# A change to a kernel

A Trainium2 kernel in raw Bass. Each change is traced through the code before it is run; then its result is given, and at the end why.

## The inputs

From the reference program:

~~~python
kernel_name = 'mk_gnn_preln_d2_gnn_r64_4d40ad'
~~~

The reference program's inputs, by name, type and shape:

~~~text
x: float32 [100000, 64]
src: int32 [25000]
dst: int32 [25000]
edge_attr_8: float32 [25000, 8]
L0_gnn_Wq: float32 [64, 64]
L0_gnn_Wk: float32 [64, 64]
L0_gnn_Wv: float32 [64, 64]
L1_gnn_W1l: float32 [64, 128]
L1_gnn_b1: float32 [128]
L1_gnn_W1r: float32 [64, 128]
L1_gnn_W2l: float32 [128, 64]
L1_gnn_b2: float32 [64]
L1_gnn_W2r: float32 [128, 64]
~~~

## The kernel

This version passes the check below. Parts that the changes do not touch are left out, as marked.

~~~python
import concourse.bass as bass
from concourse import mybir
from contextlib import ExitStack
import math
N, E, D, HEADS, HID = 100000, 25000, 64, 4, 128
HD = D // HEADS
P = 128
COLS = -(-E // P)
TILES = 4
ROUNDS = COLS // TILES
W = D + HEADS
PAD_KEY = N + TILES * P
WHOLE = P - 16
TABLE = -(-(PAD_KEY + 1) // (ROUNDS * P // 4)) * (ROUNDS * P // 4)
EPS = 1e-5
ROWS = 16
CHUNK = P * ROWS
FULL = N // CHUNK
TAIL = (N - FULL * CHUNK) // ROWS
TAIL_WHOLE = TAIL // 16 * 16
PAST = (FULL + 1) * CHUNK
NB = 4
LEAD = 3
EARLY = range(NB, 2 * NB + 1)
LATE = 3 * NB
THIN, BARE = 4, 2
RING = 2 * NB
LEADS = [3 + e // 16 for e in range(ROUNDS)]
ZW = TABLE * W // (ROUNDS * P)
ZA = TABLE * D // (ROUNDS * P)
assert COLS == ROUNDS * TILES and FULL + 1 == ROUNDS and FULL * CHUNK + TAIL * ROWS == N and (FULL + 1) * CHUNK <= TABLE
assert TABLE * W % (ROUNDS * P) == 0 == TABLE * D % (ROUNDS * P)
LO = 256
HI = (N - 1) // LO + 1
HIST_TILES = 10
HIST_ROUNDS = -(-COLS // HIST_TILES)
FIND_TILES = 7
FIND_FROM = HIST_ROUNDS + 1
FINDS = COLS // FIND_TILES
assert FINDS * FIND_TILES == COLS and FIND_FROM + FINDS <= ROUNDS
R8 = 8
UNITS = 2 * (FULL + 1)
DIRECT = 24
PLACES = 14
KEPT = ROUNDS - 1 + PLACES
LAST = UNITS - DIRECT - KEPT
NX = 12
V_ROWS = R8 - 3
X_AHEAD = 6
AHEAD = 26
ALIKE, MORE = 6, 16
EDGE_AT = [DIRECT - 2 + e + max(e - ALIKE, 0) * MORE // (ROUNDS - 1 - ALIKE) for e in range(ROUNDS)]
assert DIRECT % 2 == KEPT % 2 == LAST % 2 == NX % 2 == PLACES % 2 == 0 and LAST <= NX and len(set(EDGE_AT)) == ROUNDS
def pieces(j):
    return j * (j + 1) // 2 * P
def gnn_kernel(nc, x, src, dst, Wq, Wk, Wv, W1l, b1, W1r, W2l, b2, W2r, out):
    fp32, bf16, i32 = mybir.dt.float32, mybir.dt.bfloat16, mybir.dt.int32
    ALU, ACT, AX = mybir.AluOpType, mybir.ActivationFunctionType, mybir.AxisListType
    V, A, T = nc.vector, nc.scalar, nc.tensor
    ctx = ExitStack()
    with ctx:
        def sb(name, shape, dt=fp32):
            return ctx.enter_context(nc.sbuf_tensor(name, shape, dt))
        def pb(name, shape, dt=fp32):
            return ctx.enter_context(nc.psum_tensor(name, shape, dt))
        def sem(name):
            return ctx.enter_context(nc.semaphore(name))
        def two(make, name, *shape):
            return [make(f"{name}{n}", *shape) for n in range(2)]
        def ring(make, name, *shape):
            return [make(f"{name}{n}", *shape) for n in range(NB)]
        att_sums = nc.dram_tensor("att_sums", [TABLE, W], fp32).ap()
        agg_sums = nc.dram_tensor("agg_sums", [TABLE, D], fp32).ap()
        x1_dram = nc.dram_tensor("x1_dram", [TABLE, D], fp32).ap()
        key_dram = nc.dram_tensor("key_dram", [2 * COLS, P], fp32).ap()
        lo_dram = nc.dram_tensor("lo_dram", [COLS, P], bf16).ap()
# ... lines 77 to 79 left out
        def place(*shape):
            nonlocal taken
            n = math.prod(shape)
            taken += n
            assert taken <= PLACES * R8 * D
            names = "abc"[:len(shape)]
            return places[:, taken - n:taken].rearrange(f"p ({' '.join(names)}) -> p {' '.join(names)}", **dict(zip(names, shape))) \
                if len(shape) > 1 else places[:, taken - n:taken]
# ... lines 88 to 148 left out
        keyT = free[:, at:at + 4 * P].rearrange("p (a w) -> p a w", a=4)
# ... lines 150 to 166 left out
        mean2 = sb("mean2", [P, ROWS])
        diff = sb("diff", [P, ROWS])
        ssq = sb("ssq", [P, ROWS])
        ssq2 = sb("ssq2", [P, ROWS])
        logv = sb("logv", [P, ROWS])
        rstd = sb("rstd", [P, ROWS])
        shift = sb("shift", [P, R8])
        both_r = two(sb, "both_r", [P, TILES])
        half_r = two(sb, "half_r", [P, TILES])
        weight = sb("weight", [P, TILES, HEADS])
        x_pair = [t[:].rearrange("p (j e d) -> p j e d", e=2, d=D) for t in got]
        att_got = [t[:, 0:TILES * W].rearrange("p (t w) -> p t w", w=W) for t in got]
        catT = two(sb, "catT", [P, 4 * P])
        gT = two(sb, "gT", [P, 4 * P])
        h_mid, h_pair = (t[:].rearrange("p (j e d) -> p j e d", e=2, d=D) for t in gT)
        x_mid = [t[:, :, 0, :] for t in (h_mid, h_pair)]
        hT = catT[0]
        att = sb("att", [P, TILES, HEADS])
        att_c = sb("att_c", [P, TILES, HEADS])
        z_inv = sb("z_inv", [P, TILES, HEADS])
        parts = sb("parts", [P, 3, TILES * D])
        h_e = [parts[:, n].rearrange("p (t d) -> p t d", d=D) for n in range(2)]
        upper = parts[:].rearrange("p k c -> p (k c)").bitcast(bf16).rearrange("p (k c two) -> p k c two", k=3, two=2)[:, :, :, 1]
        upper_of = upper.rearrange("p k (t d) -> p t k d", d=D)
        zn = sb("zn", [P, ROWS, HEADS])
        area = sb("area", [P, (NX + 2 * NB) * R8 * D])
        assert NB * ROWS * (D + W) <= (NX + 2 * NB) * R8 * D
        xb = [area[:, n * ROWS * D:(n + 1) * ROWS * D].rearrange("p (r d) -> p r d", d=D) for n in range(NB)]
        tb = [area[:, NB * ROWS * D + n * ROWS * W:NB * ROWS * D + (n + 1) * ROWS * W].rearrange("p (r w) -> p r w", w=W) for n in range(NB)]
        HALF = R8 * D
        xa = [area[:, n * HALF:(n + 1) * HALF].rearrange("p (r d) -> p r d", d=D) for n in range(NX)]
        cat = [area[:, (NX + 2 * n) * HALF:(NX + 2 * n + 2) * HALF].rearrange("p (r e d) -> p r e d", e=2, d=D) for n in range(NB)]
        bank = pb("bank", [P, 8, 512])
        HT, SUMS = bank[:, 1, :], [bank[:, 4, :], bank[:, 5, :]]
        QKV = bank[:, 2:4, 0:6 * D].rearrange("p a (t w) -> p a t w", t=2)
        HIST, KEYS_T = bank[:, 6:8, :], bank[:, 6, :]
        CATT, G = bank[:, 0:2, :], [bank[:, 2, :], bank[:, 3, :]]
        UPTO, N_ATT, E_ATT = bank[:, 0, :], bank[:, 2:4, :].rearrange("p a (r d) -> p (a r) d", d=D), bank[:, 6, 0:TILES * D].rearrange("p (t d) -> p t d", d=D)
        MSG, Y = bank[:, 4, 0:TILES * D], [bank[:, 6, :], bank[:, 7, :]]
        AT = (0, 3, 1, 2)
        PARTS = bank[:, 4:6, :].rearrange("p a w -> p (a w)")[:, TILES * D:]
        s_w, s_keys = sem("weights_in"), sem("edges_in")
        s_fill, s_mask, s_ones = sem("filled"), sem("masks_made"), sem("constants_set")
        s_plain, s_upto = sem("masks_filled"), sem("upto_in_psum")
        s_z0, s_z1, s_out = sem("att_sums_zeroed"), sem("agg_sums_zeroed"), sem("out_begun")
        x_rows_ready = sem("x_rows_ready")
        s_b2, s_b2all = sem("b2_ready"), sem("b2_repeated")
        v_step, a_step = sem("vector_step"), sem("scalar_step")
        parts_ready, partsT, partsT_copied, parts_out = sem("parts_ready"), sem("partsT_done"), sem("partsT_copied"), sem("parts_stored")
        low_ready, high_ready, hist_done = sem("low_ready"), sem("high_ready"), sem("hist_done")
        hist_copied, hist_split = sem("hist_copied"), sem("hist_split")
        lo_row_in = two(sem, "lo_row_in")
        lowT_ready, find_done, found_read = sem("lowT_ready"), sem("find_done"), sem("found_read")
        key_flat, key_rows_out = sem("keys_flat"), sem("key_rows_stored")
        key_row_in = two(sem, "key_row_in")
        same_done, sum_done = sem("same_done"), sem("sum_done")
        sums_ready, row_ready = sem("sums_ready"), sem("sum_row_ready")
        scattered, round_begun = sem("scattered"), sem("round_begun")
        waits_met = sem("waits_met")
        got_early = [sem(f"got_x_early{n}") for n in range(len(EARLY))]
        got_x, got_att, got_agg = ring(sem, "got_x"), ring(sem, "got_att"), two(sem, "got_agg")
        agg_here = sem("agg_batches_here")
        mean_ready, ssq_ready, rstd_ready = sem("mean_ready"), sem("ssq_ready"), sem("rstd_ready")
        h_ready, hT_done, hT_copied = sem("h_ready"), sem("hT_done"), sem("hT_copied")
        qkv_done, q_copied, att_ready, exp_ready = sem("qkv_done"), sem("q_copied"), sem("att_ready"), sem("exp_ready")
        vals_ready, kept_x, kept_h = sem("vals_ready"), sem("kept_x"), sem("kept_h")
        xm_ready, he_ready = sem("x_centred"), sem("h_edge_ready")
        loaded = [sem(f"chunk_loaded{n}") for n in range(NB)]
        stored = [sem(f"chunk_stored{n}") for n in range(NB)]
        x1_ready = sem("x1_ready")
        x1_in = [sem(f"x1_in{n}") for n in range(NX)]
        agg_in = ring(sem, "agg_in")
        direct_out = [sem(f"direct_stored{n}") for n in range(NX)]
        shift_ready, rest_ready, cat_ready, y_read, msg_ready = sem("shift_ready"), sem("rest_of_cat_ready"), sem("cat_ready"), sem("y_read"), sem("messages_ready")
        catT_done, catT_copied, g_done, g_ready, w2_done = sem("catT_done"), sem("catT_copied"), sem("g_done"), sem("g_ready"), sem("w2_done")
        kept_out = sem("kept_added")
        last_out = [sem(f"last_added{n}") for n in range(NX // 2)]
        def chunk_of(t):
            return t[0:FULL * CHUNK, :].rearrange("(c p r) w -> c p (r w)", p=P, r=ROWS), \
                t[FULL * CHUNK:N, :].rearrange("(p r) w -> p (r w)", r=ROWS)
        def all_chunks_of(t):
            return t[0:(FULL + 1) * CHUNK, :].rearrange("(c p r) w -> c p (r w)", p=P, r=ROWS)
        def unit_of(t, u):
            return all_chunks_of(t)[u // 2][:, u % 2 * R8 * D:(u % 2 + 1) * R8 * D]
        def kept_at(t, n):
            if t < PLACES:
                return places[:, t * R8 * D:(t + n) * R8 * D]
            return big[:, (t - PLACES) * R8 * D:(t - PLACES + n) * R8 * D]
        def bcast(col, inner):
            return col.unsqueeze(len(col.shape)).broadcast_to([*col.shape, inner])
        def pair_of(i):
            if i in EARLY:
                return x_early[i - NB], got_early[i - NB], 128
            elsewhere = len([e for e in EARLY if e < i and e % NB == i % NB])
            return x_pair[i % NB], got_x[i % NB], (i // NB + 1 - elsewhere) * 128
        def hist_tiles(i):
            return range(HIST_TILES * i, min(HIST_TILES * (i + 1), COLS))
        def node_group(s, q):
            return 2 * s + len([a for a in EDGE_AT if a < s]) + q
        def edge_group(e):
            return 2 * (EDGE_AT[e] + 1) + e
        def edge_behind(s):
            return EDGE_AT.index(s) if s in EDGE_AT else None
        def key_row_of(b):
            flat = key_dram.rearrange("c p -> (c p)")[b * TILES * P:(b + 1) * TILES * P]
            return flat.rearrange("(a n) -> a n", a=1).broadcast_to([P, TILES * P])
        ALL = UNITS
        SAGE, OUT = ROUNDS, 2 * ROUNDS
        block = ctx.enter_context(nc.Block())
        @block.sync
        def _(sp):
            last = E - (P - 1) * COLS
            flat = src_key[:].rearrange("p a b -> p (a b)")
            sp.wait_ge(s_fill, 1)
            for a, z in ((0, WHOLE), (WHOLE, P - 1)):
                sp.dma_start(flat[a:z, :], src[a * COLS:z * COLS].rearrange("(p c) -> p c", c=COLS)).then_inc(s_keys, 16)
            sp.dma_start(flat[P - 1:P, 0:last], src[(P - 1) * COLS:E].rearrange("(p c) -> p c", p=1)).then_inc(s_keys, 16)
            sp.wait_ge(s_fill, 3)
            for to, of in ((wqkv[0:D, 0:D], Wq), (wqkv[D:P, D:2 * D], Wk), (wqkv[D:P, 2 * D:3 * D], Wv),
                           (w1[0:D, :], W1l), (w1[D:P, :], W1r), (w2l[:, :], W2l), (w2r[:, :], W2r),
                           (b1c[:, :], b1.rearrange("(p a) -> p a", a=1)),
                           (b2f[:, :], b2.rearrange("(a n) -> a n", a=1).broadcast_to([3, D])),
                           (b2w, b2.rearrange("(a n) -> a n", a=1).broadcast_to([P, D]))):
                sp.dma_start(to, of).then_inc(s_w, 16)
            sp.wait_ge(s_fill, 4)
            att_flat, agg_flat = (t.rearrange("n w -> (n w)").rearrange("(c p f) -> c p f", c=ROUNDS, p=P)
                                  for t in (att_sums, agg_sums))
            with sp.Fori(0, ROUNDS) as c:
                sp.dma_start(att_flat[c], zeros).then_inc(s_z0, 16)
            sp.wait_ge(partsT_copied, 2)
            sp.dma_start(lo_dram[0:P, :], loT[:, 0, :]).then_inc(parts_out, 16)
            sp.dma_start(lo_dram[P:COLS, :], loT[2 * P - COLS:P, 1, :]).then_inc(parts_out, 16)
            def load_lo_row(r):
                if r == 0:
                    sp.wait_ge(hist_done, HIST_ROUNDS)
                    sp.wait_ge(parts_out, 32)
                if r >= 2:
                    sp.wait_ge(lowT_ready, r - 1)
                w = FIND_TILES * P
                row = lo_dram.rearrange("c p -> (c p)")[r * w:(r + 1) * w].rearrange("(a n) -> a n", a=1)
                sp.dma_start(lo_row[r % 2], row.broadcast_to([P, w])).then_inc(lo_row_in[r % 2], 16)
            sp.dma_start(out[PAST:TABLE, :].rearrange("(p r) w -> p (r w)", r=ROWS - 2), zeros[0:(TABLE - PAST) // (ROWS - 2), 0:(ROWS - 2) * D]).then_inc(s_out, 16)
            sp.wait_ge(s_b2all, 1)
            begun = DIRECT
            for c in range(ROUNDS):
                sp.wait_ge(h_ready, min(c, ROUNDS - LEAD) + 1)
                sp.dma_start(agg_flat[c], zeros[:, 0:ZA]).then_inc(s_z1, 16)
                if 0 <= c - FIND_FROM + 1 < FINDS:
                    load_lo_row(c - FIND_FROM + 1)
                for u in range(begun, DIRECT + (UNITS - DIRECT) * (c + 1) // ROUNDS):
                    sp.dma_start(unit_of(out, u), b2all).then_inc(s_out, 16)
                    begun = u + 1
            assert begun == UNITS
            x_chunks, x_t = chunk_of(x)
            att_chunks, x1_chunks = all_chunks_of(att_sums), all_chunks_of(x1_dram)
            def flat(tile):
                return tile.rearrange("p r w -> p (r w)")
            def load_x(c):
                if c == 0:
                    for a, z in ((0, TAIL_WHOLE), (TAIL_WHOLE, TAIL)):
                        sp.dma_start(flat(xb[0][a:z]), x_t[a:z, :]).then_inc(loaded[0], 16)
                else:
                    sp.dma_start(flat(xb[c % NB]), x_chunks[c - 1]).then_inc(loaded[c % NB], 16)
            def load_sums(c):
                sp.dma_start(flat(tb[c % NB]), att_chunks[c - 1 if c else FULL]).then_inc(loaded[c % NB], 16)
            sp.wait_ge(s_ones, 4)
            for c in range(NB - 1):
                load_x(c)
            sp.wait_ge(scattered, 64 * SAGE)
            for c in range(NB - 1):
                load_sums(c)
            for c in range(ROUNDS):
                if c + NB - 1 < ROUNDS:
                    if c:
                        sp.wait_ge(stored[(c - 1) % NB], ((c - 1) // NB + 1) * 16)
                    load_x(c + NB - 1)
                    load_sums(c + NB - 1)
                sp.wait_ge(x1_ready, c + 1)
                sp.dma_start(x1_chunks[c - 1 if c else FULL], flat(xb[c % NB])).then_inc(stored[c % NB], 16)
            for n in range(NB):
                sp.wait_ge(stored[n], 16 * len(range(n, ROUNDS, NB)))
            def load_x1(s):
                if s >= NX:
                    if s - NX < DIRECT:
                        sp.wait_ge(direct_out[s % NX], 16 * (s // NX))
                    else:
                        sp.wait_ge(y_read, s - NX + 1)
                sp.dma_start(xa[s % NX].rearrange("p r d -> p (r d)"), unit_of(x1_dram, s)).then_inc(x1_in[s % NX], 16)
            def load_agg(s):
                if s >= NB:
                    sp.wait_ge(catT_done, node_group(s - NB, 1) + 1)
                sp.dma_start(cat[s % NB][:, :, 0, :], unit_of(agg_sums, s).rearrange("p (r d) -> p r d", d=D)).then_inc(agg_in[s % NB], 16)
            def load_key_row(i):
                b = OUT + i
                sp.wait_ge(same_done, b - 1)
                sp.dma_start(key_row[b % 2][:], key_row_of(SAGE + i)).then_inc(key_row_in[b % 2], 16)
            def store_direct(s):
                sp.wait_ge(y_read, s + 1)
                sp.dma_start(unit_of(out, s), xa[s % NX].rearrange("p r d -> p (r d)")).then_inc(direct_out[s % NX], 16)
# ... lines 366 to 386 left out
            for n in range(NX // 2):
                sp.wait_ge(last_out[n], 16 * len([s for s in range(DIRECT + KEPT, ALL) if s % NX == 2 * n]))
            sp.wait_ge(s_out, 16 * (UNITS + 1 - DIRECT))
        @block.gpsimd
        def _(pool):
            G_ = nc.gpsimd
            G_.memset(src_key[:], PAD_KEY).then_inc(s_fill, 1)
            G_.memset(dst_key[:], PAD_KEY).then_inc(s_fill, 1)
            G_.memset(wqkv[:], 0.0).then_inc(s_fill, 1)
            G_.memset(zeros, 0.0).then_inc(s_fill, 1)
# ... lines 397 to 407 left out
            def after_waits():
                pool.sem_inc(waits_met, 1)
            def gather(to, table, row, s):
                pool.indirect_dma_start(out=to, out_offset=None, in_=table,
                                        in_offset=bass.IndirectOffsetOnAxis(ap=row, axis=0)).then_inc(s, 16)
            def scatter(b, table, row_of, values, begun=waits_met):
                pool.wait_ge(sums_ready, b + 1)
                if b < OUT:
                    pool.wait_ge(row_ready, b + 1)
                if b:
                    pool.wait_ge(scattered, 64 * b)
                pool.sem_inc(begun, 1)
                for j in range(TILES):
                    pool.indirect_dma_start(out=table, out_offset=bass.IndirectOffsetOnAxis(ap=row_of(j), axis=0),
                                            in_=values[:, j, :], in_offset=None, compute_op=ALU.add).then_inc(scattered, 16)
            def scatter_att(i):
                scatter(i, att_sums, lambda j: sum_row[i % NB][:, j:j + 1], sums[i % NB][:].rearrange("p (t w) -> p t w", w=W))
            def scatter_agg(i):
                scatter(SAGE + i, agg_sums, lambda j: dst_row[:, i, j:j + 1],
                        sums[(SAGE + i) % NB][:, 0:TILES * D].rearrange("p (t d) -> p t d", d=D))
            def scatter_out(i):
                scatter(OUT + i, out, lambda n: dst_row[:, i, AT[n]:AT[n] + 1],
                        lead[i % RING].rearrange("p (t d) -> p t d", d=D), round_begun)
            def gather_x(i, those=range(2 * TILES)):
                to, landed, _ = pair_of(i)
                for n in those:
                    j, end = n // 2, n % 2
                    c = end * TILES + j
                    gather(to[:, j, end, :], x, x_rows[:, i, c:c + 1], landed)
# ... lines 437 to 445 left out
            for i in range(EARLY.stop + 1, LATE + 1):
                for those in (range(0, 3), range(3, 6), range(6, 8)):
# ... lines 448 to 450 left out
                    done += 1
            assert done == LATE + 1 - LEAD
            for i in range(LATE + 1, ROUNDS):
                pool.wait_ge(h_ready, i - NB + 1)
                pool.wait_ge(kept_x, i - NB + 1)
                after_waits()
                gather_x(i)
                scatter_att(i - LEAD)
            for i in range(ROUNDS - LEAD, ROUNDS):
                scatter_att(i)
            pool.wait_ge(scattered, 64 * SAGE)
            pool.wait_ge(s_z1, 16 * ROUNDS)
            def gather_att(i, those=range(TILES)):
                if i >= NB and 0 in those:
                    pool.wait_ge(he_ready, i - NB + 1)
                after_waits()
                for j in those:
                    gather(att_got[i % NB][:, j, :], att_sums, src_key[:, i, j:j + 1], got_att[i % NB])
            for i in range(ROUNDS - THIN):
                gather_att(i)
                if i >= NB:
                    scatter_agg(i - NB)
            late = [(i, a) for i in range(ROUNDS - THIN, ROUNDS) for a in range(2)]
            for r in range(THIN + NB):
                for i, a in late[len(late) * r // (THIN + NB - BARE):len(late) * (r + 1) // (THIN + NB - BARE)]:
                    gather_att(i, range(2 * a, 2 * a + 2))
                scatter_agg(ROUNDS - THIN - NB + r)
            def gather_agg(b, j):
                gather(cat_e[:, b, j, 0, :], agg_sums, src_key[:, b, j:j + 1], got_agg[b % 2])
            def agg_batch_here(b):
                pool.wait_ge(got_agg[b % 2], 64 * (b // 2 + 1))
                pool.sem_inc(agg_here, 1)
            pool.wait_ge(scattered, 64 * OUT)
            for b in range(AHEAD):
                for j in range(TILES):
# ... lines 486 to 488 left out
            for n in range(NX):
                pool.wait_ge(direct_out[n], 16 * len(range(n, DIRECT, NX)))
            pool.wait_ge(s_out, 16 * (UNITS + 1 - DIRECT))
            for i in range(ROUNDS):
                b = AHEAD + i // 2
                if i % 2 and b - 1 < ROUNDS:
                    agg_batch_here(b - 1)
                scatter_out(i)
                if b < ROUNDS:
                    for j in (0, 1) if i % 2 == 0 else (2, 3):
                        gather_agg(b, j)
            out16 = out.rearrange("(n r) w -> n (r w)", r=ROWS)
            def add(c, of, s):
                pool.indirect_dma_start(out=out16, out_offset=bass.IndirectOffsetOnAxis(ap=chunk_row[:, c:c + 1], axis=0),
                                        in_=of, in_offset=None, compute_op=ALU.add).then_inc(s, 16)
            pool.wait_ge(s_mask, 6)
            pool.wait_ge(scattered, 64 * (OUT + ROUNDS))
# ... lines 506 to 518 left out
        def _(dve):
            steps = 0
            def mark(ins):
                nonlocal steps
                ins.then_inc(v_step, 1)
                steps += 1
                return steps
            def link(ins):
                dve.wait_ge(v_step, mark(ins))
            V.memset(eps[:], EPS).then_inc(s_ones, 1)
            V.memset(ones3[:], 1.0).then_inc(s_ones, 1)
            V.memset(xb[0], 0.0).then_inc(s_ones, 1)
            V.memset(tb[0], 0.0).then_inc(s_ones, 1)
            dve.wait_ge(s_keys, 96)
            dve.wait_ge(s_mask, 6)
            for n, key in enumerate((src_key, dst_key)):
                one = slice(n * TILES, (n + 1) * TILES)
                half = keys_f[:, n * ROUNDS:(n + 1) * ROUNDS]
                V.tensor_scalar(x_rows[:, 0:ROUNDS, one], key[:], float(N - 1), None, ALU.min).then_inc(x_rows_ready, 1)
                V.tensor_copy(half[:, :, 0:TILES], key[:])
                link(V.tensor_tensor(half[:, :, TILES:], spare[:], key[:], ALU.subtract))
            V.tensor_copy(UPTO, upto[:]).then_inc(s_upto, 1)
            V.tensor_copy(cnt_inv[:], src_key[:])
            V.tensor_copy(cnt_sq[:], dst_key[:]).then_inc(key_flat, 1)
            flat_key = dst_key[:].rearrange("p a b -> p (a b)")
            link(V.tensor_scalar(part_i[:], flat_key, LO - 1, None, ALU.bitwise_and))
            link(V.tensor_copy(lo_f[:], part_i[:]))
            link(V.tensor_scalar(part_i[:], flat_key, 8, None, ALU.logical_shift_right))
            V.tensor_copy(lane[:], lane_i[:])
            V.tensor_copy(count_f, count_i)
            link(V.tensor_copy(hi_f[:], part_i[:]))
            V.tensor_scalar(hi_half[:], hi_f[:], 0.5, None, ALU.add).then_inc(parts_ready, 1)
            dve.wait_ge(s_w, 16 * 10)
            V.tensor_copy(b2all.rearrange("p (r d) -> p r d", d=D), b2w.unsqueeze(1).broadcast_to([P, R8, D])).then_inc(s_b2all, 1)
            link(V.tensor_copy(b2part[:, 0, :], b2f[:]))
            link(V.tensor_tensor(b2rest[:, 0, :], b2f[:], b2part[:, 0, :], ALU.subtract))
            link(V.tensor_copy(b2part[:, 1, :], b2rest[:, 0, :]))
            link(V.tensor_tensor(b2rest[:, 1, :], b2rest[:, 0, :], b2part[:, 1, :], ALU.subtract))
            link(V.tensor_copy(b2part[:, 2, :], b2rest[:, 1, :]))
            link(V.tensor_scalar(b2sel[:], b2part[:, 0, :], ident[0:3, 0:1], None, ALU.mult))
            for n in (1, 2):
                link(V.scalar_tensor_tensor(out=b2sel[:], in0=b2part[:, n, :], scalar=ident[0:3, n:n + 1], in1=b2sel[:],
                                            op0=ALU.mult, op1=ALU.add))
            V.tensor_copy(b2rows[:], b2sel[:].unsqueeze(1).broadcast_to([3, R8, D])).then_inc(s_b2, 1)
            def compare(b):
                dve.wait_ge(key_row_in[b % 2], 16 * (b // 2 + 1))
                dve.wait_ge(s_upto, 1)
                if b >= 2:
                    dve.wait_ge(sum_done, b - 1)
                for j in range(TILES):
                    w = (j + 1) * P
                    ins = V.scalar_tensor_tensor(out=same[b % 2][:, pieces(j):pieces(j + 1)], in0=key_row[b % 2][:, 0:w],
                                                 scalar=keys_f[:, b, j:j + 1], in1=UPTO[:, (TILES - 1 - j) * P:],
                                                 op0=ALU.is_equal, op1=ALU.mult, accum_out=count[:, j:j + 1])
                ins.then_inc(same_done, 1)
            def target(b):
                dve.wait_ge(same_done, b + 1)
                if SAGE > b >= NB:
                    dve.wait_ge(scattered, 64 * (b - NB + 1))
                key = keys_f[:, b, :]
                link(V.scalar_tensor_tensor(out=pushed[:], in0=count[:], scalar=1.0, in1=key[:, TILES:], op0=ALU.is_gt, op1=ALU.mult))
                to = sum_row[b % NB][:] if b < SAGE else dst_row[:, b - SAGE, :]
                V.tensor_tensor(to, pushed[:], key[:, 0:TILES], ALU.add).then_inc(row_ready, 1)
            def deviations(of, n, negative=False):
                for r in range(n):
# ... lines 584 to 586 left out
                if negative:
                    V.scalar_tensor_tensor(out=mean2[:, 0:n], in0=even[:, :, 1], scalar=-1.0, in1=odd[:, :, 1],
                                           op0=ALU.mult, op1=ALU.subtract).then_inc(mean_ready, 1)
                else:
                    V.tensor_tensor(mean2[:, 0:n], even[:, :, 1], odd[:, :, 1], ALU.add)
                landed = mark(V.tensor_tensor(diff[:, 0:n], even[:, :, 1], odd[:, :, 1], ALU.subtract))
# ... lines 593 to 595 left out
            def statistics(of, n, negative=False):
                deviations(of, n, negative)
                V.tensor_tensor(ssq[:, 0:n], ssq2[:, 0:n], diff[:, 0:n], ALU.add).then_inc(ssq_ready, 1)
            def centre(of, to, n):
                return V.scalar_tensor_tensor(out=to, in0=bcast(mean2[:, 0:n], D), scalar=-0.5, in1=of, op0=ALU.mult, op1=ALU.add)
            def scaled(of, to, n):
                return V.scalar_tensor_tensor(out=to, in0=of, scalar=0.0, in1=bcast(rstd[:, 0:n], D), op0=ALU.max, op1=ALU.mult)
            def by_head(t):
                return t.rearrange("p t (h d) -> p t h d", h=HEADS)
            def scores(i):
                dve.wait_ge(qkv_done, i + 1)
                dve.wait_ge(q_copied, i + 1)
                link(V.tensor_tensor(qk[:].rearrange("p (a t) d -> p a t d", a=2), QKV[:, :, :, D:2 * D],
                                     q_sb[:].rearrange("p (a t) d -> p a t d", a=2), ALU.mult))
                link(V.reduce_sum(att[:], by_head(qk[:]), axis=AX.X))
                link(V.tensor_tensor(att[:], att[:], bcast(both_r[i % 2][:], HEADS), ALU.mult))
                V.tensor_scalar(att_c[:], att[:], 10.0, -10.0, ALU.min, ALU.max).then_inc(att_ready, 1)
            def weighted(i):
                dve.wait_ge(exp_ready, i + 1)
                link(V.tensor_tensor(weight[:], vals[i % 2][:, :, D:W], bcast(half_r[i % 2][:], HEADS), ALU.mult))
                for a in range(2):
                    tiles = slice(2 * a, 2 * a + 2)
                    ins = V.tensor_tensor(by_head(vals[i % 2][:, tiles, 0:D]), by_head(QKV[:, a, :, 2 * D:3 * D]),
                                          bcast(weight[:, tiles, :], HD), ALU.mult)
                ins.then_inc(vals_ready, 1)
            def low_bytes(i):
                if i >= 2:
                    dve.wait_ge(hist_done, i - 1)
                for t, c in enumerate(hist_tiles(i)):
                    ins = V.tensor_scalar(low[i % 2][:, t, :], count_f[:, 0:LO], lo_f[:, c:c + 1], None, ALU.is_equal)
                ins.then_inc(low_ready, 1)
            def split_hist():
                dve.wait_ge(hist_copied, 1)
                link(V.tensor_tensor(hist_d, hist_f[:, :, 0:HI], hist_f[:, :, 1:HI + 1], ALU.subtract))
                link(V.tensor_copy(hist_hi, hist_d))
                V.tensor_tensor(hist_lo, hist_d, hist_hi, ALU.subtract).then_inc(hist_split, 1)
            def transposed_low(r):
                dve.wait_ge(lo_row_in[r % 2], 16 * (r // 2 + 1))
                if r >= 2:
                    dve.wait_ge(find_done, FIND_TILES * (r - 1))
                for h in range(2):
                    ins = V.tensor_scalar(lowT[r % 2][:, h, :], lo_row[r % 2], lane[:, h:h + 1], None, ALU.is_equal)
                ins.then_inc(lowT_ready, 1)
            def find(r, those):
                if not 0 <= r < FINDS:
                    return
                for c in (FIND_TILES * r + t for t in those):
                    dve.wait_ge(find_done, c + 1)
                    if c >= 2:
                        dve.wait_ge(found_read, c - 1)
                    V.scalar_tensor_tensor(out=found[c % 2], in0=count_f[:, 0:HI], scalar=hi_f[:, c:c + 1],
                                           in1=HIST[:, c % 2, 0:HI], op0=ALU.is_equal, op1=ALU.mult,
                                           accum_out=cnt[:].rearrange("p i t -> p (i t)")[:, c:c + 1]).then_inc(found_read, 1)
            for i in range(ROUNDS):
# ... lines 650 to 660 left out
                ends = rstd[:, 0:2 * TILES].rearrange("p (j e) -> p j e", e=2)
                V.scalar_tensor_tensor(out=both_r[i % 2][:], in0=ends[:, :, 0], scalar=0.25, in1=ends[:, :, 1], op0=ALU.mult, op1=ALU.mult)
                V.tensor_scalar(half_r[i % 2][:], ends[:, :, 1], 0.5, None, ALU.mult)
                if i:
                    weighted(i - 1)
                target(i)
                if i < HIST_ROUNDS:
                    low_bytes(i)
                if i == HIST_ROUNDS:
                    split_hist()
                if 0 <= i - FIND_FROM + 1 < FINDS:
                    transposed_low(i - FIND_FROM + 1)
            scores(ROUNDS - 1)
            weighted(ROUNDS - 1)
            dve.wait_ge(found_read, COLS)
            link(V.tensor_scalar(cnt[:], cnt[:], 1.0, None, ALU.max))
            V.tensor_tensor(cnt_sq[:], cnt[:], cnt[:], ALU.mult)
            link(V.reciprocal(cnt_inv[:], cnt[:]))
            dve.wait_ge(kept_x, ROUNDS)
            for i in range(ROUNDS):
                n, b = i % NB, SAGE + i
                sums_e, sums_n = att_got[n], tb[n]
                dve.wait_ge(got_att[n], (i // NB + 1) * 64)
                e_sum = mark(V.tensor_scalar(z_inv[:], sums_e[:, :, D:W], 1e-8, None, ALU.add))
                dve.wait_ge(loaded[n], (i // NB + 1) * 32 + (16 if n == 0 else 0))
                n_sum = mark(V.tensor_scalar(zn[:], sums_n[:, :, D:W], 1e-8, None, ALU.add))
                dve.wait_ge(v_step, e_sum)
                e_inv = mark(V.reciprocal(z_inv[:], z_inv[:]))
                dve.wait_ge(v_step, n_sum)
                n_inv = mark(V.reciprocal(zn[:], zn[:]))
                dve.wait_ge(v_step, e_inv)
                e_mul = mark(V.tensor_tensor(by_head(E_ATT), by_head(sums_e[:, :, 0:D]), bcast(z_inv[:], HD), ALU.mult))
                dve.wait_ge(v_step, n_inv)
                n_mul = mark(V.tensor_tensor(by_head(N_ATT), by_head(sums_n[:, :, 0:D]), bcast(zn[:], HD), ALU.mult))
                dve.wait_ge(v_step, e_mul)
                e_add = mark(V.tensor_tensor(x1_e[:], E_ATT, edge[:, i], ALU.add))
                dve.wait_ge(v_step, n_mul)
                V.tensor_tensor(xb[n], xb[n], N_ATT, ALU.add).then_inc(x1_ready, 1)
                dve.wait_ge(v_step, e_add)
                dve.wait_ge(rstd_ready, b)
                deviations(x1_e[:], TILES)
                link(V.scalar_tensor_tensor(out=ssq[:, 0:TILES], in0=ssq2[:, 0:TILES], scalar=D * EPS, in1=diff[:, 0:TILES], op0=ALU.add, op1=ALU.add))
                V.tensor_tensor(ssq[:, TILES:2 * TILES], ssq[:, 0:TILES], cnt_sq[:, i, :], ALU.mult).then_inc(ssq_ready, 1)
                if i >= 2:
                    dve.wait_ge(kept_h, i - 1)
                centre(x1_e[:], x_mid[i % 2], TILES).then_inc(xm_ready, 1)
                compare(b)
                target(b)
            def node_statistics(s):
                dve.wait_ge(x1_in[s % NX], 16 * (s // NX + 1))
                dve.wait_ge(rstd_ready, OUT + s)
                statistics(xa[s % NX], R8, True)
            def node_norm(s):
# ... lines 714 to 716 left out
                V.scalar_tensor_tensor(out=shift[:], in0=mean2[:, 0:R8], scalar=0.5, in1=rstd[:, 0:R8],
                                       op0=ALU.mult, op1=ALU.mult).then_inc(shift_ready, 1)
                dve.wait_ge(shift_ready, s + 1)
                if s >= NB:
# ... lines 721 to 724 left out
            def output(s):
                dve.wait_ge(w2_done, node_group(s, 1) + 1)
                own = xa[s % NX]
                to = kept_at(s - DIRECT, 1).rearrange("p (r d) -> p r d", d=D) if DIRECT <= s < DIRECT + KEPT else own
                V.tensor_tensor(to, own, Y[s % 2].rearrange("p (r d) -> p r d", d=D), ALU.add).then_inc(y_read, 1)
            def equal(i):
                b = OUT + i
                dve.wait_ge(key_row_in[b % 2], 16 * (b // 2 + 1))
                dve.wait_ge(sum_done, b - 1)
                for j in range(TILES):
                    ins = V.tensor_scalar(same16[b % 2][:, pieces(j):pieces(j + 1)], key_row[b % 2][:, 0:(j + 1) * P],
                                          keys_f[:, SAGE + i, j:j + 1], None, ALU.is_equal)
                ins.then_inc(same_done, 1)
            def message(i):
                dve.wait_ge(w2_done, edge_group(i) + 1)
                if i:
                    dve.wait_ge(sum_done, OUT + i)
                link(V.tensor_tensor(parts[:, 0].rearrange("p (t d) -> p t d", d=D), MSG.rearrange("p (t d) -> p t d", d=D),
                                     bcast(cnt_inv[:, i, :], D), ALU.mult))
                link(V.tensor_tensor(parts[:, 1], parts[:, 0], upper[:, 0], ALU.subtract))
                V.tensor_tensor(parts[:, 2], parts[:, 1], upper[:, 1], ALU.subtract).then_inc(msg_ready, 1)
            def total(i):
                b = OUT + i
                dve.wait_ge(sum_done, b + 1)
                dve.wait_ge(scattered, 64 * (OUT + max(i - RING + 1, 0)))
                V.reduce_sum(lead[i % RING].rearrange("p (t d) -> p t d", d=D),
                             PARTS.rearrange("p (t k d) -> p t d k", k=3, d=D), axis=AX.X).then_inc(sums_ready, 1)
# ... lines 752 to 775 left out
        def _(act):
            steps = 0
            def load_key_row(b):
                if b >= 2:
                    act.wait_ge(same_done, b - 1)
                A.dma_start(key_row[b % 2][:], key_row_of(b)).then_inc(key_row_in[b % 2], 16)
            def rsqrt(n, r, bias):
                nonlocal steps
                act.wait_ge(ssq_ready, r + 1)
                A.activation(logv[:, 0:n], ssq[:, 0:n], ACT.Ln, bias=bias, scale=1.0 / D).then_inc(a_step, 1)
                steps += 1
                act.wait_ge(a_step, steps)
                A.activation(rstd[:, 0:n], logv[:, 0:n], ACT.Exp, scale=-0.5).then_inc(rstd_ready, 1)
            def copy_sums(b, of, width):
                act.wait_ge(sum_done, b + 1)
                if b >= NB:
                    act.wait_ge(scattered, 64 * (b - NB + 1))
                A.copy(sums[b % NB][:, 0:TILES * width], of[:, 0:TILES * width]).then_inc(sums_ready, 1)
# ... lines 794 to 796 left out
            for a, z in ((0, WHOLE), (WHOLE, P - 1)):
                A.dma_start(flat[a:z, :], dst[a * COLS:z * COLS].rearrange("(p c) -> p c", c=COLS)).then_inc(s_keys, 16)
            A.dma_start(flat[P - 1:P, 0:last], dst[(P - 1) * COLS:E].rearrange("(p c) -> p c", p=1)).then_inc(s_keys, 16)
            A.preload_act_table_set("natural_log_exp_and_others")
            act.wait_ge(s_ones, 4)
            act.wait_ge(s_w, 16 * 10)
            act.wait_ge(partsT, 1)
            A.copy(keyT, KEYS_T.rearrange("p (a w) -> p a w", a=4)).then_inc(a_step, 1)
            steps += 1
            act.wait_ge(a_step, steps)
            for n in range(2):
                A.dma_start(key_dram[n * COLS:n * COLS + P, :], keyT[:, 2 * n, :]).then_inc(key_rows_out, 16)
                A.dma_start(key_dram[n * COLS + P:(n + 1) * COLS, :], keyT[2 * P - COLS:P, 2 * n + 1, :]).then_inc(key_rows_out, 16)
            A.copy(loT, HIST[:, 1, 0:2 * P].rearrange("p (a w) -> p a w", a=2)).then_inc(partsT_copied, 2)
            act.wait_ge(key_rows_out, 64)
            load_key_row(0)
            load_key_row(1)
            def q_and_exp(i):
                act.wait_ge(qkv_done, i + 1)
                if i:
                    act.wait_ge(att_ready, i)
                A.copy(q_sb[:].rearrange("p (a t) d -> p a t d", a=2), QKV[:, :, :, 0:D]).then_inc(q_copied, 1)
                act.wait_ge(att_ready, i + 1)
                if i >= 2:
                    act.wait_ge(sum_done, i - 1)
                A.activation(vals[i % 2][:, :, D:W], att_c[:], ACT.Exp).then_inc(exp_ready, 1)
            def high_steps(i):
                if i >= 2:
                    act.wait_ge(hist_done, i - 1)
                for t, c in enumerate(hist_tiles(i)):
                    ins = A.activation(high[i % 2][:, t, :], count_f, ACT.Sign, bias=hi_half[:, c:c + 1], scale=-1.0)
                ins.then_inc(high_ready, 1)
# ... lines 829 to 854 left out
            for i in range(ROUNDS):
# ... lines 856 to 861 left out
                for j in range(TILES):
                    ins = A.activation(h_e[i % 2][:, j, :], x_mid[i % 2][:, j, :], ACT.Relu, scale=rstd[:, TILES + j:TILES + j + 1])
                ins.then_inc(he_ready, 1)
                if i + 2 < ROUNDS:
                    load_key_row(b + 2)
# ... lines 867 to 870 left out
            def hidden(g):
                act.wait_ge(g_done, g + 1)
                if g >= 2:
                    act.wait_ge(w2_done, g - 1)
                A.activation(gT[g % 2][:], G[g % 2], ACT.Relu, bias=b1c[:, 0:1]).then_inc(g_ready, 1)
            def group(g):
                act.wait_ge(catT_done, g + 1)
                if g >= 2:
                    act.wait_ge(g_done, g - 1)
                A.activation(catT[g % 2][:], CATT[:, g % 2, :], ACT.Relu).then_inc(catT_copied, 1)
                if g:
                    hidden(g - 1)
            def node_rest(s):
                act.wait_ge(shift_ready, s + 1)
                if s >= NB:
                    act.wait_ge(catT_done, node_group(s - NB, 1) + 1)
                for r in range(V_ROWS, R8):
                    ins = A.activation(cat[s % NB][:, r, 1, :], xa[s % NX][:, r, :], ACT.Relu, bias=shift[:, r:r + 1], scale=rstd[:, r:r + 1])
                ins.then_inc(rest_ready, 1)
            def node_rsqrt(s):
                rsqrt(R8, OUT + s, eps[:, 0:1])
# ... lines 892 to 894 left out
            for s in range(ALL):
# ... lines 896 to 899 left out
                e = edge_behind(s)
                if e is not None:
                    group(edge_group(e))
                if s + 2 < ALL:
# ... lines 904 to 906 left out
        def _(pe):
            def sum_up(b, to, values, width):
                pe.wait_ge(same_done, b + 1)
                for i in range(TILES):
                    for j in range(i, TILES):
                        ins = T.matmul(to[:, i * width:(i + 1) * width], same[b % 2][:, pieces(j) + i * P:pieces(j) + (i + 1) * P],
                                       values[:, j, :], start=(j == i), stop=(j == TILES - 1))
                ins.then_inc(sum_done, 1)
            pe.wait_ge(s_mask, 6)
            pe.wait_ge(s_ones, 4)
            pe.wait_ge(s_w, 16 * 10)
            pe.wait_ge(key_flat, 1)
            for n, first in enumerate((0, COLS - P)):
                for m, keys in enumerate((cnt_inv, cnt_sq)):
                    T.transpose(KEYS_T[:, (2 * m + n) * P:(2 * m + n + 1) * P], keys[:].rearrange("p i t -> p (i t)")[:, first:first + P], ident[:])
            pe.wait_ge(parts_ready, 1)
            for n, first in enumerate((0, COLS - P)):
                ins = T.transpose(HIST[:, 1, n * P:(n + 1) * P], lo_f[:, first:first + P], ident[:])
            ins.then_inc(partsT, 1)
            pe.wait_ge(partsT_copied, 2)
            def sum_attention(i):
                pe.wait_ge(vals_ready, i + 1)
                if i >= 2:
                    pe.wait_ge(sums_ready, i - 1)
                sum_up(i, SUMS[i % 2], vals[i % 2], W)
            def build_hist(i):
                pe.wait_ge(low_ready, i + 1)
                pe.wait_ge(high_ready, i + 1)
                for t, c in enumerate(hist_tiles(i)):
                    for h in range(2):
                        ins = T.matmul(HIST[:, h, 0:HI + 1], low[i % 2][:, t, h * P:(h + 1) * P], high[i % 2][:, t, :],
                                       start=(c == 0), stop=(c == COLS - 1))
                ins.then_inc(hist_done, 1)
            def find(r):
                pe.wait_ge(lowT_ready, r + 1)
                if r == 0:
# ... lines 943 to 970 left out
            for i in range(ROUNDS):
                b = SAGE + i
                pe.wait_ge(he_ready, i + 1)
                pe.wait_ge(sums_ready, b - 1)
                sum_up(b, SUMS[b % 2], h_e[i % 2], D)
            pe.wait_ge(sums_ready, OUT)
            pe.wait_ge(found_read, COLS)
            pe.wait_ge(s_b2, 1)
            def transposes(g, of):
                if g >= 2:
                    pe.wait_ge(catT_copied, g - 1)
                for t in range(4):
                    ins = T.transpose(CATT[:, g % 2, t * P:(t + 1) * P], of(t), ident[:])
                ins.then_inc(catT_done, 1)
            def node_transposes(s, q):
                if q == 0:
                    pe.wait_ge(cat_ready, s + 1)
                    pe.wait_ge(agg_in[s % NB], 16 * (s // NB + 1))
                if q == V_ROWS // TILES:
                    pe.wait_ge(rest_ready, s + 1)
                transposes(node_group(s, q), lambda t: cat[s % NB][:, 4 * q + t].rearrange("p e d -> p (e d)"))
            def edge_transposes(i):
                pe.wait_ge(agg_here, i + 1)
                pe.wait_ge(kept_h, i + 1)
                transposes(edge_group(i), lambda t: cat_e[:, i, t].rearrange("p e d -> p (e d)"))
            def times_w1(g):
                pe.wait_ge(catT_copied, g + 1)
                if g >= 2:
                    pe.wait_ge(g_ready, g - 1)
                T.matmul(G[g % 2], w1[:], catT[g % 2][:], start=True, stop=True).then_inc(g_done, 1)
# ... lines 1001 to 1014 left out
            def edge_w2(i):
                g = edge_group(i)
                pe.wait_ge(g_ready, g + 1)
                if i:
                    pe.wait_ge(sums_ready, OUT + i)
                for t in range(TILES):
                    ins = T.matmul(MSG[:, t * D:(t + 1) * D], gT[g % 2][:, t * P:(t + 1) * P], w2l[:], start=True, stop=True)
                ins.then_inc(w2_done, 1)
# ... lines 1023 to 1033 left out
            def second_layer(g):
                for s in range(ALL):
                    if g in (node_group(s, 0), node_group(s, 1)):
                        return node_w2(s, g - node_group(s, 0))
                edge_w2(next(e for e in range(ROUNDS) if edge_group(e) == g))
            def layers_behind(g):
                if g >= 1:
                    times_w1(g - 1)
                if g >= 2:
                    second_layer(g - 2)
# ... lines 1044 to 1057 left out
_INS = ["x", "src", "dst", "L0_gnn_Wq", "L0_gnn_Wk", "L0_gnn_Wv", "L1_gnn_W1l", "L1_gnn_b1", "L1_gnn_W1r",
        "L1_gnn_W2l", "L1_gnn_b2", "L1_gnn_W2r"]
def kernel(**inputs):
# ... lines 1061 to 1065 left out
    for name in _INS:
        a = np.ascontiguousarray(inputs[name])
        arrays[f"in_{name}"] = a
        args.append(nc.dram_tensor(f"in_{name}", a.shape, mybir.dt.from_np(a.dtype), kind="ExternalInput").ap())
    out = nc.dram_tensor("out", (TABLE, D), mybir.dt.float32, kind="ExternalOutput").ap()
# ... lines 1071 to 1074 left out
~~~

## The check

Each version is built for the chip and then run in the instruction-level simulator with its race detector on. The run must end, and the outputs must be finite and agree with the reference within bounds. A version can fail by a data race, a semaphore race, a deadlock, NaN or inf, wrong values, a read of memory that it has not written, or a refusal by the build. The simulator fills memory that was never written with NaN and refuses most reads of bytes that still belong to an earlier tile.

## Change 1, to the kernel above

~~~diff
--- before.py
+++ after.py
@@ -25,6 +25,9 @@
 LATE = 3 * NB
 THIN, BARE = 4, 2
 RING = 2 * NB
+ATT_RATE = 8
+ATT_BY_SP = [-(-P * (t + 1) // ATT_RATE) + 3 for t in range((ROUNDS - THIN - 4) * ATT_RATE // P)]
+assert NB <= ATT_BY_SP[0] and ATT_BY_SP[-1] < ROUNDS - THIN and all(P * (t + 2) // ATT_RATE >= i for t, i in enumerate(ATT_BY_SP))
 LEADS = [3 + e // 16 for e in range(ROUNDS)]
 ZW = TABLE * W // (ROUNDS * P)
 ZA = TABLE * D // (ROUNDS * P)
@@ -193,6 +196,10 @@
         assert NB * ROWS * (D + W) <= (NX + 2 * NB) * R8 * D
         xb = [area[:, n * ROWS * D:(n + 1) * ROWS * D].rearrange("p (r d) -> p r d", d=D) for n in range(NB)]
         tb = [area[:, NB * ROWS * D + n * ROWS * W:NB * ROWS * D + (n + 1) * ROWS * W].rearrange("p (r w) -> p r w", w=W) for n in range(NB)]
+        past = area[:, NB * ROWS * (D + W):]
+        x_tile = [past[:, n * D:(n + 1) * D] for n in range(3)]
+        att_tile = [past[:, (3 + n) * D + n * HEADS:(4 + n) * D + (n + 1) * HEADS] for n in range(2)]
+        in_rows = past[:, 6 * D:6 * D + 4 * P].bitcast(i32).rearrange("p (m a w) -> p m a w", m=2, a=2)
         HALF = R8 * D
         xa = [area[:, n * HALF:(n + 1) * HALF].rearrange("p (r d) -> p r d", d=D) for n in range(NX)]
         cat = [area[:, (NX + 2 * n) * HALF:(NX + 2 * n + 2) * HALF].rearrange("p (r e d) -> p r e d", e=2, d=D) for n in range(NB)]
@@ -210,6 +217,7 @@
         s_plain, s_upto = sem("masks_filled"), sem("upto_in_psum")
         s_z0, s_z1, s_out = sem("att_sums_zeroed"), sem("agg_sums_zeroed"), sem("out_begun")
         x_rows_ready = sem("x_rows_ready")
+        in_rows_ready = sem("tile_rows_ready")
         s_b2, s_b2all = sem("b2_ready"), sem("b2_repeated")
         v_step, a_step = sem("vector_step"), sem("scalar_step")
         parts_ready, partsT, partsT_copied, parts_out = sem("parts_ready"), sem("partsT_done"), sem("partsT_copied"), sem("parts_stored")
@@ -223,6 +231,7 @@
         sums_ready, row_ready = sem("sums_ready"), sem("sum_row_ready")
         scattered, round_begun = sem("scattered"), sem("round_begun")
         waits_met = sem("waits_met")
+        got_att_tile = two(sem, "got_att_tile")
         got_early = [sem(f"got_x_early{n}") for n in range(len(EARLY))]
         got_x, got_att, got_agg = ring(sem, "got_x"), ring(sem, "got_att"), two(sem, "got_agg")
         agg_here = sem("agg_batches_here")
@@ -259,6 +268,20 @@
                 return x_early[i - NB], got_early[i - NB], 128
             elsewhere = len([e for e in EARLY if e < i and e % NB == i % NB])
             return x_pair[i % NB], got_x[i % NB], (i // NB + 1 - elsewhere) * 128
+        def rows_of_tile(m, c, a, z):
+            return in_rows[c:c + 1, m, 0, a:z] if c < P else in_rows[c - COLS + P:c - COLS + P + 1, m, 1, a:z]
+        def some_rows(sp, m, c, table, last, to, a, z, s):
+            for r in range(a, z, 4):
+                _, rows = nc.values_load_multi_w_load_instructions(
+                    rows_of_tile(m, c, r, r + 4), engines=(mybir.EngineType.SP,), min_val=0, max_val=last,
+                    skip_runtime_bounds_check_because="each index lies in the table: the DMA checks it too")
+                for p, row in enumerate(rows, r):
+                    sp.dma_start(to[p:p + 1, :], table[bass.ds(row, 1), :]).then_inc(s, 16)
+        def att_runs(i):
+            if i not in ATT_BY_SP:
+                return [(slice(0, TILES), att_got[i % NB])]
+            return [(slice(0, TILES - 1), att_got[i % NB][:, 0:TILES - 1, :]),
+                    (slice(TILES - 1, TILES), att_tile[ATT_BY_SP.index(i) % 2].rearrange("p (t w) -> p t w", t=1))]
         def hist_tiles(i):
             return range(HIST_TILES * i, min(HIST_TILES * (i + 1), COLS))
         def node_group(s, q):
@@ -330,6 +353,7 @@
             def load_sums(c):
                 sp.dma_start(flat(tb[c % NB]), att_chunks[c - 1 if c else FULL]).then_inc(loaded[c % NB], 16)
             sp.wait_ge(s_ones, 4)
+            sp.wait_ge(in_rows_ready, 2)
             for c in range(NB - 1):
                 load_x(c)
             sp.wait_ge(scattered, 64 * SAGE)
@@ -341,6 +365,12 @@
                         sp.wait_ge(stored[(c - 1) % NB], ((c - 1) // NB + 1) * 16)
                     load_x(c + NB - 1)
                     load_sums(c + NB - 1)
+                for t, i in enumerate(ATT_BY_SP):
+                    a, z = max(ATT_RATE * c - P * t, 0), min(ATT_RATE * (c + 1) - P * t, P)
+                    if a < z:
+                        if a == 0 and t >= 2:
+                            sp.wait_ge(he_ready, ATT_BY_SP[t - 2] + 1)
+                        some_rows(sp, 0, i * TILES + TILES - 1, att_sums, PAD_KEY, att_tile[t % 2], a, z, got_att_tile[t % 2])
                 sp.wait_ge(x1_ready, c + 1)
                 sp.dma_start(x1_chunks[c - 1 if c else FULL], flat(xb[c % NB])).then_inc(stored[c % NB], 16)
             for n in range(NB):
@@ -467,7 +497,7 @@
                 for j in those:
                     gather(att_got[i % NB][:, j, :], att_sums, src_key[:, i, j:j + 1], got_att[i % NB])
             for i in range(ROUNDS - THIN):
-                gather_att(i)
+                gather_att(i, range(TILES - (i in ATT_BY_SP)))
                 if i >= NB:
                     scatter_agg(i - NB)
             late = [(i, a) for i in range(ROUNDS - THIN, ROUNDS) for a in range(2)]
@@ -560,6 +590,9 @@
                 link(V.scalar_tensor_tensor(out=b2sel[:], in0=b2part[:, n, :], scalar=ident[0:3, n:n + 1], in1=b2sel[:],
                                             op0=ALU.mult, op1=ALU.add))
             V.tensor_copy(b2rows[:], b2sel[:].unsqueeze(1).broadcast_to([3, R8, D])).then_inc(s_b2, 1)
+            dve.wait_ge(partsT_copied, 2)
+            V.tensor_copy(in_rows[:, 0], keyT[:, 0:2, :]).then_inc(in_rows_ready, 1)
+            V.tensor_scalar(in_rows[:, 1], keyT[:, 2:4, :], float(N - 1), None, ALU.min).then_inc(in_rows_ready, 1)
             def compare(b):
                 dve.wait_ge(key_row_in[b % 2], 16 * (b // 2 + 1))
                 dve.wait_ge(s_upto, 1)
@@ -679,9 +712,12 @@
             dve.wait_ge(kept_x, ROUNDS)
             for i in range(ROUNDS):
                 n, b = i % NB, SAGE + i
-                sums_e, sums_n = att_got[n], tb[n]
-                dve.wait_ge(got_att[n], (i // NB + 1) * 64)
-                e_sum = mark(V.tensor_scalar(z_inv[:], sums_e[:, :, D:W], 1e-8, None, ALU.add))
+                sums_n = tb[n]
+                dve.wait_ge(got_att[n], (i // NB + 1) * 64 - 16 * len([e for e in ATT_BY_SP if e <= i and e % NB == n]))
+                if i in ATT_BY_SP:
+                    dve.wait_ge(got_att_tile[ATT_BY_SP.index(i) % 2], 16 * P * (ATT_BY_SP.index(i) // 2 + 1))
+                for run, sums_e in att_runs(i):
+                    e_sum = mark(V.tensor_scalar(z_inv[:, run], sums_e[:, :, D:W], 1e-8, None, ALU.add))
                 dve.wait_ge(loaded[n], (i // NB + 1) * 32 + (16 if n == 0 else 0))
                 n_sum = mark(V.tensor_scalar(zn[:], sums_n[:, :, D:W], 1e-8, None, ALU.add))
                 dve.wait_ge(v_step, e_sum)
@@ -689,7 +725,8 @@
                 dve.wait_ge(v_step, n_sum)
                 n_inv = mark(V.reciprocal(zn[:], zn[:]))
                 dve.wait_ge(v_step, e_inv)
-                e_mul = mark(V.tensor_tensor(by_head(E_ATT), by_head(sums_e[:, :, 0:D]), bcast(z_inv[:], HD), ALU.mult))
+                for run, sums_e in att_runs(i):
+                    e_mul = mark(V.tensor_tensor(by_head(E_ATT[:, run]), by_head(sums_e[:, :, 0:D]), bcast(z_inv[:, run], HD), ALU.mult))
                 dve.wait_ge(v_step, n_inv)
                 n_mul = mark(V.tensor_tensor(by_head(N_ATT), by_head(sums_n[:, :, 0:D]), bcast(zn[:], HD), ALU.mult))
                 dve.wait_ge(v_step, e_mul)
~~~

### Trace

**Step 1. Hunks in order.**
- Constants: `ATT_RATE = 8`, `ATT_BY_SP` and an assert.
- `area`: views `past`, `x_tile`, `att_tile`, `in_rows`.
- Semaphores: `in_rows_ready`, and two of `got_att_tile`.
- Helpers: `rows_of_tile`, `some_rows`, `att_runs`.
- SP: a wait on `in_rows_ready` for 2, then 8 single-row loads per chunk into `att_tile`.
- Pool: three gathers instead of four for the rounds in `ATT_BY_SP`.
- Vector: two writes of `in_rows` from `keyT`; a changed `got_att` count; `e_sum` and `e_mul` issued per run, touching `z_inv` and PSUM bank 6.

**Step 2. Constants.** COLS = 196, ROUNDS = 49, PAD_KEY = 100512, TABLE = 65 * 1568 = 101920. The list length is (49 - 4 - 4) * 8 // 128 = 328 // 128 = 2. For t=0, `-(-128 // 8) + 3` = 19; for t=1 it is 35. The assert: 4 <= 19, 35 < 45, 32 >= 19, 48 >= 35. It holds. With two entries the branch `t >= 2` never runs, and each `att_tile` is filled once.

**Step 3. Space inside `area`.** The width is 20 * 512 = 10240. `xb` and `tb` end at 64 * 132 = 8448, so `past` has 1792 columns. `att_tile[0]` is past[192:260] and `att_tile[1]` is past[260:328], each 68 wide. `in_rows` is past[384:896], giving m=2, a=2, w=128. No overlap among these. In absolute columns the tiles are 8640 to 8776 and `in_rows` is 8832 to 9344, which lie in `cat[2]` (8192 to 9216) and `cat[3]` (9216 to 10240).

**Step 4. Can `cat` be written too early?** The printed `load_agg` calls can only be issued by SP after its chunk loop, whose last trip waits `x1_ready` for 49. Vector reads the tile in `e_mul` before the `x1_ready` increment of the same round, so the reads at rounds 19 and 35 are behind that wait. SP's own reads of `in_rows` feed row DMAs whose landing Vector awaited. Vector and ScalarE writes to `cat` follow `node_statistics`, which waits on `x1_in`, loaded by SP after the loop. `node_norm` is partly left out, but it uses those statistics. The alias is ordered.

**Step 5. What fills `in_rows`?** PE transposes `cnt_inv` (src keys) into blocks 0 and 1 and `cnt_sq` (dst keys) into blocks 2 and 3, with first columns 0 and 68. ScalarE copies all four to `keyT`, waits on `a_step`, then issues the `loT` copy that raises `partsT_copied` by 2. Vector waits for 2, so `keyT` is complete. Blocks 0:2 are src, matching m=0. Values are whole numbers up to 100512, exact in fp32, converted on the copy to int32. Shapes are [128, 2, 128] on both sides.

**Step 6. Does that wait deadlock?** ScalarE needs `s_ones`, `s_w` and `partsT`; PE needs `key_flat` and `parts_ready`. Vector raises `s_ones`, `key_flat` and `parts_ready` above the new wait. No cycle.

**Step 7. Is `keyT` reused before Vector reads it?** The layout of `free` is in left-out lines. Vector's copy stands before its round loop, so anything behind `h_ready` or `same_done` comes later; a reuse by another engine earlier than that cannot be seen. This stays an unseen point, not a fault.

**Step 8. Row selection.** Round 19, tile 3 is column 79, below 128: partition 79, block 0. Round 35 gives column 143: partition 143 - 196 + 128 = 75, block 1, whose first column is 68, and 68 + 75 = 143. The element along w is the edge's partition p, and SP writes `to[p:p+1, :]`. This is the row that `src_key[:, i, 3:4]` selected before. Each `values_load` reads a [1, 4] int32 slice; the maximum 100512 is inside the table. Source and destination are both [1, 68].

**Step 9. Order of the loads against the table.** SP passes `scattered` at 64 * 49, the full count of phase one, before its chunk loop. Later scatters go to `agg_sums` and `out`, so `att_sums` is only read from here on. `in_rows_ready` is awaited at 2, which needs both increments.

**Step 10. Run SP's loop.** c=0: t=0 gives a=0, z=8; t=1 gives a=0 and z=-120, so nothing. c=15: rows 120 to 128. c=16: t=1 rows 0 to 8. c=31: rows 120 to 128. c=32 to 48: nothing. Each tile gets 128 DMAs, hence 2048 on its own semaphore. Vector waits `16 * P * 1` = 2048, the entire count, so no partial arrival can satisfy it.

**Step 11. Can SP and Vector block each other?** At c=15 SP issues its rows, then waits `x1_ready` for 16. Vector needs tile 0 only at round 19, after 19 increments. At c=31 SP needs at most 32 while round 35 consumes tile 1. Both close with room.

**Step 12. `got_att` counts.** Both 19 and 35 use slot 3. Round 15: 256. Round 19: 320 - 16 = 304, and Pool issued 256 + 48 = 304. Round 23: 384 - 16 = 368. Round 35: 576 - 32 = 544, and Pool's eight full gathers plus two of three give 512 + 32 + ... corrected below.

**Step 13. Correction of that sum.** Slot 3 up to 35 has nine rounds: seven full (448) and two short (96), total 544, equal to the wait. Round 47: 768 - 32 = 736 = 10 * 64 + 96. Reuse is held by `he_ready` at i - 3, after the older round's wait was met, so later increments do not mix in.

**Step 14. Vector's split operations.** At round 19 run 0:3 takes `att_got[3][:, 0:3, :]` and run 3:4 takes the tile as [128, 1, 68]. The stale fourth column of `att_got[3]` is not read. `z_inv[:, run]` covers all four tiles. The two `mark` calls leave `e_sum` as the later count, and `wait_ge(v_step, e_sum)` covers both. The same holds for `e_mul` before `e_add` reads `E_ATT`. The Trainium skill's page on VectorE says a same-engine read after write needs a semaphore; each one is present. Each multiply has two SBUF inputs from partition 0 and writes fp32 to bank 6, as its unsplit form did, while PE writes SUMS in banks 4 and 5.

**Step 15. Build.** Three more semaphores bring the printed total near 125, under the 256 on the core, of which some are reserved. `x_tile` and the m=1 rows go unused. SP issues 64 loads of four registers; how the left-out `kernel` lines handle registers is not shown.

**Step 16. Weighing.** No printed line yields a fault. The riskiest new access is SP's row writes into `att_tile`, read by Vector; `wait_ge(got_att_tile[...], 16 * P * ...)` closes it. The remaining doubt is the lifetime of `keyT` and register pressure. The forecast is a pass.

Verdict before the run: it passes the check (chance of passing: 84 in 100).

### Result

The version passed the check.

## Why change 1 passed

A near version failed with a data race:

~~~text
PsumBankConflict: PSUM bank conflict (core 0): Activation READ(bank) and the earlier DVE READ(bank) both use PSUM bank 6, partitions 0-31, and nothing orders them: the earlier instruction is DVE instruction #22 and engine Activation is only synchronized with DVE instructions through #20.
Prior Instruction I-8151 : DVE TensorScalarPtr out=[dt.int32@area_set+9088:[[10240, 128], [1, 256]]] in=[dt.float32@bank_set+3328:[[4096, 128], [1, 256]], 99999] op0=AluOpType.min reverse0=False op1=AluOpType.bypass reverse1=False apply_transpose=False is_tensor_scalar_addr=False is_scalar_tensor_tensor=False is_tensor_tensor_scan=False negate_second_output=False  update:S[tile_rows_ready]++1
[cut]
~~~

From that version to this one (the hunks that bear on the fault; 2 others are left out):

~~~diff
--- before.py
+++ after.py
@@ -579,7 +579,4 @@
             link(V.tensor_copy(hi_f[:], part_i[:]))
             V.tensor_scalar(hi_half[:], hi_f[:], 0.5, None, ALU.add).then_inc(parts_ready, 1)
-            dve.wait_ge(partsT, 1)
-            V.tensor_copy(in_rows[:, 0], KEYS_T[:, 0:2 * P].rearrange("p (a w) -> p a w", a=2)).then_inc(in_rows_ready, 1)
-            V.tensor_scalar(in_rows[:, 1], KEYS_T[:, 2 * P:].rearrange("p (a w) -> p a w", a=2), float(N - 1), None, ALU.min).then_inc(in_rows_ready, 1)
             dve.wait_ge(s_w, 16 * 10)
             V.tensor_copy(b2all.rearrange("p (r d) -> p r d", d=D), b2w.unsqueeze(1).broadcast_to([P, R8, D])).then_inc(s_b2all, 1)
@@ -594,4 +591,7 @@
                                             op0=ALU.mult, op1=ALU.add))
             V.tensor_copy(b2rows[:], b2sel[:].unsqueeze(1).broadcast_to([3, R8, D])).then_inc(s_b2, 1)
+            dve.wait_ge(partsT_copied, 2)
+            V.tensor_copy(in_rows[:, 0], keyT[:, 0:2, :]).then_inc(in_rows_ready, 1)
+            V.tensor_scalar(in_rows[:, 1], keyT[:, 2:4, :], float(N - 1), None, ALU.min).then_inc(in_rows_ready, 1)
             def compare(b):
                 dve.wait_ge(key_row_in[b % 2], 16 * (b // 2 + 1))
@@ -962,5 +962,4 @@
             ins.then_inc(partsT, 1)
             pe.wait_ge(partsT_copied, 2)
-            pe.wait_ge(in_rows_ready, 2)
             def sum_attention(i):
                 pe.wait_ge(vals_ready, i + 1)
~~~

The easiest place to break is the fill of `in_rows`. The keys first lie in `KEYS_T`, which is `bank[:, 6, :]`, and ScalarE copies them out after `act.wait_ge(partsT, 1)`. In the near version Vector read the same bank behind its own `dve.wait_ge(partsT, 1)`. Both engines were ordered behind PE and not against each other. The message names the Vector instruction: its input `bank_set+3328` is 6 * 512 + 256, and it updates `tile_rows_ready`. The Activation partner is not printed; likely it is `A.copy(keyT, KEYS_T...)`.

Here Vector reads `keyT` in SBUF, behind `dve.wait_ge(partsT_copied, 2)`. ScalarE raises that semaphore with the `loT` copy, issued only after `act.wait_ge(a_step, steps)` confirmed the `keyT` copy. So `keyT` is whole, and Vector has no bank 6 read left there. PE's `pe.wait_ge(in_rows_ready, 2)` could therefore go: `pe.wait_ge(partsT_copied, 2)` still covers ScalarE's reads before PE reuses the bank.

The rule is in the message and in the Trainium skill's PSUM page: two engines may not touch one bank and quadrant at once, and ScalarE-read with VectorE-read counts. The page reports that pairing as an error on trn2; this kernel was not run on a chip.

The trace in hindsight. The forecast was right. Step 5 decided it: it follows `keyT` through `a_step` to `partsT_copied`. It does not ask whether Vector and ScalarE meet in bank 6, and step 16 ranks `att_tile` as the riskiest access instead, so the near version's hazard is closed without being named.

Step 12 is false in "Pool's eight full gathers plus two of three": slot 3 has nine rounds up to 35, seven full (448) and two short (96), 544 in all, as step 13 corrects. Step 15's "near 125" is the count before the change; with three more it is 128.

Steps 4, 7 and 15 leaned on left-out lines. The pass settles step 7's doubt about reuse of `keyT`, for the simulator only, and step 15's about registers.

To carry over. When a change gives a second engine data that another engine is evacuating from a PSUM bank, check that the two reads are ordered against each other and not merely both behind the producer. A read of the SBUF copy, behind a semaphore raised after that copy completed, avoids the shared bank.
